# A change to a kernel

A Trainium2 kernel in raw Bass. Each change is traced through the code before it is run; then its result is given, and at the end why.

## The kernel

This version passes the check below. Parts that the changes do not touch are left out, as marked.

~~~python
import concourse.bass as bass
from concourse import mybir
import numpy as np
from collections import namedtuple
from contextlib import ExitStack, contextmanager
F32 = mybir.dt.float32
I32 = mybir.dt.int32
ALU = mybir.AluOpType
ACT = mybir.ActivationFunctionType
AX = mybir.AxisListType
MAX_OVER_PARTITIONS = bass.bass_isa.ReduceOp.max
P = 128
F = 128
H = 4
C = F // H
HID = 2 * F
ED = 32
R = 8
T = 8
STACK = P // 32
GE = T * P
# ... lines 22 to 27 stand in the diff
ONE, AS = F, F + 1
TAB = AS + 2 * H
SUMS = AS + H
EPS = 1e-5
SOFTMAX_EPS = 1e-16
SLOPE = 0.2
SPREAD = 20.0
BIG = 3.0e38
Shapes = namedtuple("Shapes", "N E NT NP NW NG NB NBATCH BN units")
Unit = namedtuple("Unit", "u first tiles after at")
def shapes_of(n, e):
# ... lines 39 to 44 left out
def units_of(n, e, nt, ng):
# ... lines 46 to 50 left out
    units, first, at = [], 0, -APART
    for u, m in enumerate(sizes):
        end = (first + m) * P
        after = ng - 1 if end >= n else min(ng - 1, -(-(end + SLACK) * e // (n * GE)) - 1)
        at = max(after, at + APART)
        units.append(Unit(u, first, m, after, at))
        first += m
    return tuple(units)
def least_bases(sh):
    need = np.zeros(sh.NG, np.float32)
    for unit in sh.units:
        need[unit.after + 1:] = (unit.first + unit.tiles) * P
    return need
def wait(eng, sem, value):
# ... lines 65 to 70 stand in the diff
    return (sh.NBATCH + 1 - k) // 2
def sweep(eng, sh, stages):
    def at(n, parity):
        for fn, lag in stages:
            if not isinstance(n, int) or 0 <= n - lag < sh.NBATCH:
                fn(n - lag, (parity - lag) % 2)
    peeled = min(3, sh.NBATCH)
    for n in range(peeled):
        at(n, n % 2)
    if sh.NBATCH > peeled:
        with eng.Fori(1, (sh.NBATCH - 1) // 2) as j:
            for step in (1, 2):
                at(j * 2 + step, step % 2)
    if max(lag for _, lag in stages) == 1:
        at(sh.NBATCH, sh.NBATCH % 2)
class Net:
    def __init__(self, nc, ctx, sh, ins, out):
        self.nc, self.ctx, self.sh, self.ins, self.out = nc, ctx, sh, ins, out
        self.phases = 0
        def sb(name, shape, dt=F32):
            return ctx.enter_context(nc.sbuf_tensor(name, shape, dt))
# ... lines 92 to 95 left out
        self.src_i = sb("src_i", [P, sh.NG, T], I32)
        self.rel_i = sb("rel_i", [P, sh.NG, T], I32)
        self.reld = sb("reld_all", [P, sh.NG, T])
# ... lines 99 to 107 left out
        self.fast_base = sb("fast_base", [P, sh.NG])
        self.slow_base = sb("slow_base", [P, sh.NT])
        self.base_i = sb("base_i", [1, sh.NG], I32)
        self.fits = sb("fits", [1, 1], I32)
        self.narrow = sb("narrow", [1, 1], I32)
        def dram(name, shape, dt=F32):
            return nc.dram_tensor(name, shape, dt, kind="Internal").ap()
        self.gat_table = dram("gat_table", (sh.NP, TAB))
        self.adc_table = dram("adc_table", (sh.NW, 2 * H))
        self.mlp_table = dram("mlp_table", (sh.NP, HID))
        self.rel_table = dram("rel_table", (sh.NP * R, F))
        self.rel_index = dram("rel_index", (P, sh.NG, T), I32)
# ... lines 120 to 132 left out
        def sb(name, shape, dt=F32):
            return ctx.enter_context(nc.sbuf_tensor(name + tag, shape, dt))
# ... lines 135 to 145 left out
def one_tile(buf, t):
    return buf[:, bass.ds(t, 1), :].rearrange("p t f -> p (t f)")
# ... lines 148 to 178 left out
def normalise_on_act(nc, sh, out, buf, scale, shift, i):
    for t in range(sh.NB):
        tile = i * sh.NB + t
        last = nc.scalar.activation(one_tile(out, tile), one_tile(buf, tile), ACT.Identity,
                                    scale=scale[:, bass.ds(tile, 1)], bias=shift[:, bass.ds(tile, 1)])
    return last
def normalise_on_dve(nc, sh, out, buf, scale, shift, i):
    for t in range(sh.NB):
        tile = i * sh.NB + t
        last = nc.vector.tensor_scalar(one_tile(out, tile), one_tile(buf, tile), scale[:, bass.ds(tile, 1)],
                                       shift[:, bass.ds(tile, 1)], ALU.mult, ALU.add)
    return last
def prepare(net):
    nc, sh, a = net.nc, net.sh, net.ins
# ... lines 193 to 195 left out
    with phase(net, names) as s:
# ... lines 197 to 210 left out
        dst_i = s.sb("dst_i", [P, sh.NG, T], I32)
        src_i = net.src_i
        typ_i = s.sb("typ_i", [P, sh.NG, T], I32)
        rel = net.reld
        base_row = s.sb("base_row", [1, sh.NG])
        worst = s.sb("worst", [P, 2])
        worst_all = s.sb("worst_all", [P, 1])
        need = s.sb("need", [1, sh.NG])
        early = s.sb("early", [1, 2])
        slow_i = s.sb("slow_i", [P, sh.NT], I32)
# ... lines 221 to 226 left out
        def _(sp):
# ... lines 228 to 250 left out
            with nc.allow_non_contiguous_dma(reason="small weights, once"):
                for to, of in loads:
                    sp.dma_start(to, of).then_inc(s.loaded, 16)
# ... lines 254 to 259 left out
        def _(dve):
# ... lines 261 to 304 left out
            nc.vector.tensor_copy(net.fast_base[:, :], pb[:, 0:sh.NG])
            nc.vector.tensor_copy(net.gat_row[:, :, :], pr[:, 0:2 * TAB].rearrange("p (l c) -> p l c", l=2))
            dve.drain()
            nc.vector.tensor_tensor(rel[:, :, :], dst_i[:, :, :], tiled(net.fast_base[:, :], sh.NG, T), ALU.subtract)
# ... lines 309 to 328 left out
        def _(pe):
# ... lines 330 to 338 left out
            nc.tensor.matmul(pb[:, 0:sh.NG], net.ones_row[:, :], base_row[:, :], start=True, stop=True).then_inc(s.check_copied, 1)
def halves(sh):
    return [slice(0, 4), slice(4, sh.NB)]
def turn_nodes(net, s, xb, xt, px):
    nc, sh = net.nc, net.sh
    def stage(i, k):
        wait(nc.gpsimd, s.x_turned, i - 1)
        nc.gpsimd.sem_inc(s.pool_passed, 1)
        nc.gpsimd.tensor_copy(xb[:, k, :, :], net.x[:, bass.ds(i * sh.NB, sh.NB), :]).then_inc(s.x_staged, 1)
# ... lines 348 to 358 left out
def gat_tables(net, layer, keep_self):
    nc, sh = net.nc, net.sh
    names = ["pool_passed", "x_staged", "x_turned", "xt_ready", "product", "half_product", "evacuated", "tab_done", "kept", "stored0", "stored1",
             "bound", "bound_all", "adc_done", "adc_stored", "zero_done", "sp_passed"]
    with phase(net, names) as s:
# ... lines 364 to 374 left out
        table = net.gat_table.rearrange("(t p) c -> p t c", p=P)
# ... lines 376 to 378 left out
        def _(act):
            def keep(i, k):
                act.wait_ge(s.tab_done, i + 1)
                nc.scalar.copy(net.h_self[:, bass.ds(i * sh.NB, sh.NB), :], tab[:, k, :, 0:F]).then_inc(s.kept, 1)
            sweep(act, sh, [(copy, 0)] + ([(keep, 1)] if keep_self else []))
        @s.block.tensor
        def _(pe):
            def multiply(i, k):
                pe.wait_ge(s.xt_ready, i + 1)
                for q, half in enumerate(halves(sh)):
# ... lines 389 to 395 left out
        def _(dve):
            nc.vector.memset(zeros[:, :], 0.0)
            dve.drain().then_inc(s.zero_done, 1)
            def evacuate(i, k):
# ... lines 400 to 402 left out
                for q, half in enumerate(halves(sh)):
# ... lines 404 to 406 left out
                nc.vector.tensor_copy(net.att[:, bass.ds(i * sh.NB, sh.NB), :], tab[:, k, :, AS:TAB])
# ... lines 408 to 432 left out
        def _(sp):
            def store(i, k):
                sp.wait_ge(s.tab_done, i + 1)
                sp.sem_inc(s.sp_passed, 1)
                sp.dma_start(table[:, bass.ds(i * sh.NB, sh.NB), :], tab[:, k, :, :]).then_inc(stored[k], 16)
            sp.wait_ge(s.zero_done, 1)
            sp.dma_start(net.adc_table[sh.NP:sh.NW, :], zeros[:, :]).then_inc(s.adc_stored, 16)
            sweep(sp, sh, [(store, 0)])
            sp.wait_ge(s.adc_done, 1)
            sp.dma_start(net.adc_table[0:sh.NP, :].rearrange("(t p) c -> p t c", p=P), net.adc[:, :, :]).then_inc(s.adc_stored, 16)
# ... lines 443 to 445 left out
def segment_max(net, keep_self):
    nc, sh, a = net.nc, net.sh, net.ins
    names = ["started", "loaded", "gathered", "spread_over", "head_done", "c_done", "c_stored", "sp_passed",
             "pool_passed", "dve_passed"]
    with phase(net, names) as s:
        idx = s.sb("idx", [P, T], I32)
        drow = s.sb("drow", [P, GE], I32)
        rows = s.sb("rows", [P, T, TAB])
# ... lines 454 to 460 left out
        def where_wide(eng, body):
            narrow = eng.value_load(net.narrow[0:1, 0:1], min_val=0, max_val=1)
            with eng.If(narrow == 0):
                body()
        @s.block.sync
        def _(sp):
            def body():
                with sp.Fori(0, sh.NG) as g:
                    wait(sp, s.head_done, g * H)
                    sp.sem_inc(s.sp_passed, 1)
                    sp.dma_start(idx[:, :], a["src_cols"][bass.ds(g, 1), :, :].rearrange("g p t -> p (g t)")).then_inc(s.loaded, 16)
                    sp.dma_start(drow[:, :], a["dst_rows"][bass.ds(g, 1), :].rearrange("g e -> (g e)").partition_broadcast(P)).then_inc(s.loaded, 16)
                sp.wait_ge(s.c_done, 1)
                sp.dma_start(net.adc_table[0:sh.NP, :].rearrange("(t p) c -> p t c", p=P), net.adc[:, :, :]).then_inc(s.c_stored, 16)
# ... lines 475 to 477 left out
        def _(pool):
            def body():
                with pool.Fori(0, sh.NG) as g:
                    pool.wait_ge(s.loaded, (g + 1) * 32)
                    pool.sem_inc(s.pool_passed, 1)
                    for t in range(T):
                        pool.indirect_dma_start(
                            out=rows[:, t, :], out_offset=None, in_=net.gat_table[:, :],
                            in_offset=bass.IndirectOffsetOnAxis(ap=idx[:, t:t + 1], axis=0),
                        ).then_inc(s.gathered, 16)
            where_wide(pool, body)
        @s.block.tensor
        def _(pe):
            def body():
                with pe.Fori(0, sh.NG) as g:
                    pe.wait_ge(s.gathered, (g + 1) * 16 * T)
                    for h in range(H):
                        wait(pe, s.head_done, g * H + h)
                        for t in range(T):
                            last = nc.tensor.matmul(p_as[:, t * P:(t + 1) * P], rows[:, t, AS + h:AS + h + 1].broadcast_to([P, P]),
# ... lines 498 to 501 left out
        def _(dve):
            def body():
                nc.vector.memset(most[:, :, :], -BIG)
                dve.drain()
                with dve.Fori(0, sh.NG) as g:
                    dve.wait_ge(s.loaded, (g + 1) * 32)
                    for h in range(H):
                        dve.wait_ge(s.spread_over, g * H + h + 1)
                        dve.sem_inc(s.dve_passed, 1)
                        with dve.Fori(0, sh.NT) as k:
                            nc.vector.tensor_tensor(iota_base[:, :], net.iota_col[:, :], net.slow_base[:, bass.ds(k, 1)], ALU.add)
# ... lines 513 to 519 left out
                            nc.vector.tensor_tensor(most[:, bass.ds(k, 1), h], most[:, bass.ds(k, 1), h], best[:, :], ALU.max)
# ... lines 521 to 534 left out
def run_units(sh, step, pieces):
    for fn, lag in pieces:
        for unit in sh.units:
            if unit.at + lag == step:
                fn(unit)
def drive(sh, stages, pieces):
    most = max([lag for _, lag in stages] + [lag for _, lag in pieces] + [0])
    for step in range(max(sh.NG, sh.units[-1].at + 1) + most):
        for stage, lag in stages:
            if 0 <= step - lag < sh.NG:
                stage(step - lag)
        run_units(sh, step, pieces)
def drive_units(sh, pieces):
    for unit in sh.units:
        for fn, _ in pieces:
            fn(unit)
def slow_visits(eng, sh, each_group, each_window):
    with eng.Fori(0, sh.NG) as g:
        if each_group is not None:
            each_group(g)
        if each_window is not None:
            with eng.Fori(0, sh.NT) as k:
                each_window(g * sh.NT + k, k)
def pick(eng, net, fast, slow):
# ... lines 559 to 561 left out
    fits = eng.value_load(net.fits[0:1, 0:1], min_val=0, max_val=1)
    with eng.If(fits == 1):
        fast()
    with eng.Else():
        slow()
def window(eng, net, g):
    return eng.value_load(net.base_i[0:1, g:g + 1], min_val=0, max_val=net.sh.NP - 1)
def columns(unit):
    return slice(unit.first * P, (unit.first + unit.tiles) * P)
def tiles_of(unit):
    return slice(unit.first, unit.first + unit.tiles)
# ... lines 573 to 589 left out
def refine(nc, scale, shift, work, m):
    dve = nc.vector
    mean2, square, var = work[:, 0, 0:m], work[:, 2, 0:m], work[:, 3, 0:m]
    dve.tensor_tensor(square, scale[:, 0:m], scale[:, 0:m], ALU.mult)
    dve.drain()
    dve.scalar_tensor_tensor(square, square, -0.5, var, ALU.mult, ALU.mult)
    dve.drain()
    dve.scalar_tensor_tensor(scale[:, 0:m], square, 1.5, scale[:, 0:m], ALU.add, ALU.mult)
    dve.drain()
    dve.scalar_tensor_tensor(shift[:, 0:m], mean2, -0.5, scale[:, 0:m], ALU.mult, ALU.mult)
# ... lines 600 to 606 stand in the diff
    with phase(net, names, ["gathered"], RING, ["operands_in"], HALF) as s:
# ... lines 608 to 613 stand in the diff
        adw = s.sb("adw", [P, HALF, 2 * H])
        hot_t = s.sb("hot_t", [P, 2, GE])
        z = s.sb("z", [P, 2, T * H])
        z2 = s.sb("z2", [P, 2, T * H])
        sums = s.sb("sums", [P, 2, SUMS])
        six = s.sb("six", [P, UNIT, 6])
        work = s.sb("work", [P, 4, UNIT])
        scale = s.sb("scale", [P, UNIT])
        shift = s.sb("shift", [P, UNIT])
        rd = s.sb("rd", [P, UNIT, H])
# ... lines 624 to 645 left out
        table = net.mlp_table.rearrange("(t p) c -> p t c", p=P)
# ... lines 647 to 649 left out
        def all_added(unit, fast):
            return unit.after + 1 if fast else sh.NG * sh.NT
        @s.block.sync
        def _(sp):
            def load(n):
                half = n % HALF
                wait(sp, s.turned_onehot, n - HALF + 1)
                wait(sp, s.adc_gathered, n - HALF + 1)
                first = window(sp, net, n)
                sp.dma_start(drow[:, half, :], a["dst_rows"][n:n + 1, :].rearrange("g e -> (g e)").partition_broadcast(P)).then_inc(s.operands_in[half], 16)
                sp.dma_start(adw[:, half, :], net.adc_table[bass.ds(first, P), :]).then_inc(s.operands_in[half], 16)
            def store_table(unit):
                sp.wait_ge(s.tab_done, unit.u + 1)
                sp.dma_start(table[:, tiles_of(unit), :], tab[:, unit.u % 2, 0:unit.tiles, :]).then_inc(stored[unit.u % 2], 16)
# ... lines 664 to 669 stand in the diff
                sp.dma_start(drow[:, 0, :], a["dst_rows"][bass.ds(g, 1), :].rearrange("g e -> (g e)").partition_broadcast(P)).then_inc(s.index_in, 16)
                sp.wait_ge(s.added, (g + 1) * sh.NT)
                sp.sem_inc(s.sp_passed, 1)
            pieces = [(store_out if last else store_table, 9 + HALF)]
            if last:
                for k, name in enumerate(("bias", "gamma", "beta")):
                    sp.dma_start(vec[:, k, :], a[f"L3_gnn_{name}"].partition_broadcast(P)).then_inc(s.weights_in, 16)
            else:
# ... lines 678 to 684 stand in the diff
            pick(sp, net, fast, slow)
            for k in range(2):
                wait(sp, stored[k], 16 * len(sh.units[k::2]))
        @s.block.gpsimd
# ... lines 689 to 695 stand in the diff
                    ).then_inc(s.gathered[n % RING], 16)
            def gather_slow(g):
                pool.wait_ge(s.index_in, (g + 1) * 48)
                pool.sem_inc(s.pool_passed, 1)
                for t in range(T):
                    pool.indirect_dma_start(
                        out=rows[:, 0, t, :], out_offset=None, in_=net.gat_table[:, :],
                        in_offset=bass.IndirectOffsetOnAxis(ap=idx[:, t:t + 1], axis=0),
                    ).then_inc(s.gathered[0], 16)
            def fast():
                drive(sh, [(gather, 0)], [])
# ... lines 707 to 710 left out
        def _(dve):
            def by_head(ap):
                return ap.rearrange("p t (h c) -> p t h c", c=C)
            def one_hot(n):
# ... lines 715 to 717 left out
                wait(dve, s.summed, n - HALF + 1)
                nc.vector.tensor_tensor(hot[:, half, :, :], tiled(net.reld[:, n, :], T, P), over_tiles(p_iota, T, P), ALU.is_equal).then_inc(s.onehot, 1)
                wait(dve, s.adc_gathered, n - 1)
# ... lines 721 to 723 left out
                nc.vector.tensor_tensor(hot_t[:, k, :], drow[:, half, :], p_base.broadcast_to([P, GE]), ALU.is_equal).then_inc(s.turned_onehot, 1)
            def leaky(k, given):
                zk = z[:, k, :].rearrange("p (t h) -> p t h", h=H)
                z2k = z2[:, k, :].rearrange("p (t h) -> p t h", h=H)
                nc.vector.tensor_tensor(zk, given, p_adc[k][:, :, 0:H], ALU.add)
                dve.drain()
                nc.vector.scalar_tensor_tensor(z2[:, k, :], z[:, k, :], SLOPE, z[:, k, :], ALU.mult, ALU.max)
                dve.drain()
                nc.vector.tensor_tensor(zk, z2k, p_adc[k][:, :, H:2 * H], ALU.subtract)
                dve.drain()
# ... lines 734 to 740 stand in the diff
                dve.wait_ge(s.weights_ready, n + 1)
                hr = rows[:, n % RING, :, 0:F].rearrange("p t (h c) -> p t h c", c=C)
                wt = p_weight[:, n % 2, :, :].unsqueeze(3).broadcast_to([P, T, H, C])
                nc.vector.tensor_tensor(hr, hr, wt, ALU.mult).then_inc(s.messages, 1)
            def add(n):
                first = window(dve, net, n)
                dve.wait_ge(s.sums_turned, n + 1)
                part, dpart = net.acc[:, 0, bass.ds(first, P)], net.den[:, bass.ds(first, P)]
                nc.vector.tensor_tensor(part, part, p_turn[:, 0:P], ALU.add)
                nc.vector.tensor_tensor(dpart, dpart, p_turn[0:1 + H, P:2 * P], ALU.add)
# ... lines 751 to 802 left out
            def evacuate(unit):
# ... lines 804 to 806 left out
                for t in range(0, m, 2):
                    some = slice(t, min(t + 2, m))
                    nc.vector.tensor_tensor(tab[:, unit.u % 2, some, :], ph[t // 2][:, 0:some.stop - t, :], over_tiles(b1[:, :], some.stop - t, HID), ALU.add)
                dve.drain().then_inc(s.tab_done, 1)
            def slow_group(g):
                dve.wait_ge(s.index_in, (g + 1) * 48)
                dve.wait_ge(s.gathered[0], (g + 1) * 16 * T)
                dve.sem_inc(s.dve_passed, 1)
                nc.vector.tensor_copy(rows[:, 1, :, ONE], rows[:, 0, :, ONE])
            def slow_window(v, k):
                base = net.slow_base[:, bass.ds(k, 1)]
# ... lines 818 to 824 left out
                dve.drain().then_inc(s.turned_onehot, 1)
                dve.wait_ge(s.adc_gathered, v + 1)
                leaky(0, rows[:, 0, :, AS:AS + H])
                dve.wait_ge(s.weights_ready, v + 1)
                hr = [rows[:, q, :, 0:F].rearrange("p t (h c) -> p t h c", c=C) for q in range(2)]
# ... lines 830 to 833 left out
                part, dpart = net.acc[:, 0, bass.ds(k * P, P)], net.den[:, bass.ds(k * P, P)]
# ... lines 835 to 838 left out
            dve.wait_ge(s.weights_in, 16 * LOADS)
# ... lines 840 to 848 left out
            else:
# ... lines 850 to 856 left out
                dve.drain().then_inc(s.w_done, 1)
            dve.drain().then_inc(s.always, 1)
            pieces = [(divide, 4), (factors, 5)]
            pieces += [(residual, 6), (outer_factors, 7)] if last else [(evacuate, 8)]
            def fast():
                drive(sh, [(logits, 1), (one_hot, 0), (weigh, 1), (add, 2)], pieces)
            def slow():
                slow_visits(dve, sh, slow_group, slow_window)
                drive_units(sh, pieces)
            pick(dve, net, fast, slow)
        @s.block.scalar
        def _(act):
            def weights(n):
                k = n % 2
                act.wait_ge(s.logits, n + 1)
                wait(act, s.messages, n - 1)
                zk = z[:, k, :].rearrange("p (t h) -> p t h", h=H)
                nc.scalar.activation(rows[:, n % RING, :, AS:AS + H], zk, ACT.Exp)
                nc.scalar.activation(p_weight[:, k, :, :], zk, ACT.Exp).then_inc(s.weights_ready, 1)
            def copy_sums(n):
                act.wait_ge(s.summed, n + 1)
# ... lines 878 to 899 left out
            def slow_window(v, k):
                act.wait_ge(s.logits, v + 1)
                act.sem_inc(s.act_passed, 1)
                zk = z[:, 0, :].rearrange("p (t h) -> p t h", h=H)
                nc.scalar.activation(rows[:, 1, :, AS:AS + H], zk, ACT.Exp)
                nc.scalar.activation(p_weight[:, 0, :, :], zk, ACT.Exp).then_inc(s.weights_ready, 1)
                act.wait_ge(s.summed, v + 1)
                nc.scalar.copy(sums[:, 0, :], p_sum[:, 0:SUMS]).then_inc(s.sums_copied, 1)
            if last:
                act.wait_ge(s.self_logits, 1)
                nc.scalar.activation(e[:, :, :], e[:, :, :], ACT.Exp).then_inc(s.self_weights, 1)
                pieces = [(root, 4), (inner_normalise, 5), (outer_root, 6), (normalise, 7)]
            else:
                pieces = [(root, 4), (normalise, 5), (copy_x, 6)]
            def fast():
                drive(sh, [(weights, 1), (copy_sums, 1)], pieces)
            def slow():
                slow_visits(act, sh, None, slow_window)
                drive_units(sh, pieces)
            pick(act, net, fast, slow)
        @s.block.tensor
        def _(pe):
            def spread_adc(n):
                k, half = n % 2, n % HALF
                pe.wait_ge(s.turned_onehot, n + 1)
                pe.wait_ge(s.operands_in[half], (n // HALF + 1) * 32)
                wait(pe, s.logits, n - 1)
                for t in range(T):
                    end = nc.tensor.matmul(p_adc[k][:, t, 0:2 * H], hot_t[:, k, t * P:(t + 1) * P], adw[:, half, :], start=True, stop=True)
                end.then_inc(s.adc_gathered, 1)
            def add_up(n):
                pe.wait_ge(s.messages, n + 1)
                wait(pe, s.sums_copied, n)
                for t in range(T):
                    end = nc.tensor.matmul(p_sum[:, 0:SUMS], hot[:, n % HALF, t, :], rows[:, n % RING, t, 0:SUMS], start=(t == 0), stop=(t == T - 1))
                end.then_inc(s.summed, 1)
# ... lines 936 to 940 left out
            def turn_sums(unit, fast):
                pe.wait_ge(s.added, all_added(unit, fast))
                wait(pe, s.normed if last else s.tab_done, unit.u)
                for t in range(unit.tiles):
                    cols = slice((unit.first + t) * P, (unit.first + t + 1) * P)
# ... lines 946 to 958 left out
            def slow_window(v, k):
                pe.wait_ge(s.turned_onehot, v + 1)
                for t in range(T):
                    end = nc.tensor.matmul(p_adc[0][:, t, 0:2 * H], hot_t[:, 0, t * P:(t + 1) * P], net.adc[:, bass.ds(k, 1), :].rearrange("p t h -> p (t h)"), start=True, stop=True)
                end.then_inc(s.adc_gathered, 1)
                pe.wait_ge(s.messages, v + 1)
                for t in range(T):
                    end = nc.tensor.matmul(p_sum[:, 0:SUMS], hot[:, 0, t, :], rows[:, 1, t, 0:SUMS], start=(t == 0), stop=(t == T - 1))
                end.then_inc(s.summed, 1)
# ... lines 968 to 970 left out
            def pieces(fast):
                rest = [] if last else [(turn_x, 6), (multiply, 7)]
                return [(lambda unit: turn_sums(unit, fast), 3)] + rest
            def fast():
                drive(sh, [(turn, 2), (spread_adc, 0), (add_up, 1)], pieces(True))
            def slow():
                slow_visits(pe, sh, None, slow_window)
                drive_units(sh, pieces(False))
            pe.wait_ge(s.always, 1)
            if not last:
                pe.wait_ge(s.w_done, 1)
            pick(pe, net, fast, slow)
def rel_pass(net):
    nc, sh, a = net.nc, net.sh, net.ins
    names = ["always", "weights_in", "onehot", "summed", "added", "index_in", "pool_passed", "sp_passed", "dve_passed", "act_passed", "pe_passed",
             "x_turned", "xt_ready", "node_product", "variance", "rooted", "factors", "normed", "new_turned", "new_ready", "tab_product",
             "tab_done", "kept", "stored0", "stored1", "bound", "bound_all", "adc_done", "adc_stored", "zero_done"]
    with phase(net, names, ["gathered"], RING) as s:
        idx = s.sb("idx", [P, T], I32)
        dsts = s.sb("dsts", [P, T], I32)
        reld = s.sb("reld", [P, T])
        rows = s.sb("rows", [P, RING, T, F])
# ... lines 993 to 1011 left out
        table = net.gat_table.rearrange("(t p) c -> p t c", p=P)
        stored = [s.stored0, s.stored1]
        @s.block.sync
        def _(sp):
            def load_slow(g):
                sp.dma_start(idx[:, :], net.rel_index[:, bass.ds(g, 1), :].rearrange("p g t -> p (g t)")).then_inc(s.index_in, 16)
                sp.dma_start(dsts[:, :], a["dst_cols"][bass.ds(g, 1), :, :].rearrange("g p t -> p (g t)")).then_inc(s.index_in, 16)
                sp.wait_ge(s.added, (g + 1) * sh.NT)
                sp.sem_inc(s.sp_passed, 1)
            def store(unit):
                sp.wait_ge(s.tab_done, unit.u + 1)
                sp.dma_start(table[:, tiles_of(unit), :], tab[:, unit.u % 2, 0:unit.tiles, :]).then_inc(stored[unit.u % 2], 16)
            sp.dma_start(lw[:, :], a["L2_gnn_loop_weight"]).then_inc(s.weights_in, 16)
            sp.wait_ge(s.zero_done, 1)
            sp.dma_start(net.adc_table[sh.NP:sh.NW, :], zeros[:, :]).then_inc(s.adc_stored, 16)
# ... lines 1027 to 1033 left out
            sp.dma_start(net.adc_table[0:sh.NP, :].rearrange("(t p) c -> p t c", p=P), net.adc[:, :, :]).then_inc(s.adc_stored, 16)
# ... lines 1035 to 1038 left out
        def _(pool):
            def gather(n):
                wait(pool, s.summed, n - RING + 1)
                for t in range(T):
                    pool.indirect_dma_start(
                        out=rows[:, n % RING, t, :], out_offset=None, in_=net.rel_table[:, :],
                        in_offset=bass.IndirectOffsetOnAxis(ap=net.rel_i[:, n, t:t + 1], axis=0),
                    ).then_inc(s.gathered[n % RING], 16)
            def gather_slow(g):
                pool.wait_ge(s.index_in, (g + 1) * 32)
                pool.sem_inc(s.pool_passed, 1)
                for t in range(T):
                    pool.indirect_dma_start(
                        out=rows[:, 0, t, :], out_offset=None, in_=net.rel_table[:, :],
                        in_offset=bass.IndirectOffsetOnAxis(ap=idx[:, t:t + 1], axis=0),
                    ).then_inc(s.gathered[0], 16)
# ... lines 1055 to 1062 left out
        def _(dve):
            def one_hot(n):
                wait(dve, s.summed, n - HALF + 1)
                nc.vector.tensor_tensor(hot[:, n % HALF, :, :], tiled(net.reld[:, n, :], T, P), over_tiles(p_iota[:, :], T, P), ALU.is_equal).then_inc(s.onehot, 1)
            def add(n):
                first = window(dve, net, n)
                dve.wait_ge(s.summed, n + 1)
# ... lines 1070 to 1086 left out
            def evacuate(unit):
# ... lines 1088 to 1091 left out
                for t in range(0, m, 2):
                    some = slice(t, min(t + 2, m))
# ... lines 1094 to 1096 left out
            def slow_group(g):
                dve.wait_ge(s.index_in, (g + 1) * 32)
                dve.wait_ge(s.gathered[0], (g + 1) * 16 * T)
                dve.sem_inc(s.dve_passed, 1)
            def slow_window(v, k):
# ... lines 1102 to 1104 left out
                dve.drain().then_inc(s.onehot, 1)
                dve.wait_ge(s.summed, v + 1)
# ... lines 1107 to 1112 left out
            dve.drain().then_inc(s.always, 1)
            pieces = [(residual, 4), (factors, 5), (evacuate, 8)]
# ... lines 1115 to 1137 left out
        def _(act):
# ... lines 1139 to 1158 left out
            pieces = [(copy_x, 2), (root, 4), (normalise, 5), (copy_new, 6), (keep, 8)]
            act.wait_ge(s.always, 1)
# ... lines 1161 to 1166 left out
        def _(pe):
            def add_up(n):
                pe.wait_ge(s.onehot, n + 1)
                pe.wait_ge(s.gathered[n % RING], (n // RING + 1) * 16 * T)
# ... lines 1171 to 1173 left out
                end.then_inc(s.summed, 1)
# ... lines 1175 to 1179 left out
            def multiply(unit, fast):
                pe.wait_ge(s.added, unit.after + 1 if fast else sh.NG * sh.NT)
# ... lines 1182 to 1199 left out
            def slow_window(v, k):
                pe.wait_ge(s.onehot, v + 1)
                for t in range(T):
                    end = nc.tensor.matmul(p_sum[0][:, 0:P], rows[:, 0, t, :], hot[:, 0, t, :], start=(t == 0), stop=(t == T - 1))
                end.then_inc(s.summed, 1)
            def pieces(fast):
# ... lines 1206 to 1211 left out
            pe.wait_ge(s.always, 1)
            pe.wait_ge(s.weights_in, 16)
            pick(pe, net, fast, slow)
def mlp_pass(net):
    nc, sh, a = net.nc, net.sh, net.ins
    names = ["always", "weights_in", "onehot", "onehot_rest", "summed", "added", "edge_product", "pre", "deviation",
             "scaled", "hidden", "w1e_zero", "index_in", "pool_passed", "sp_passed", "dve_passed", "act_passed", "pe_passed"]
    with phase(net, names, ["gathered"], RING, ["operands_in"], HALF) as s:
# ... lines 1220 to 1222 left out
        rows = s.sb("rows", [P, RING, T, HID])
# ... lines 1224 to 1239 left out
        def _(sp):
            def load(n):
# ... lines 1242 to 1244 left out
            def load_slow(g):
                sp.dma_start(idx[:, :], a["src_cols"][bass.ds(g, 1), :, :].rearrange("g p t -> p (g t)")).then_inc(s.index_in, 16)
                sp.dma_start(dsts[:, :], a["dst_cols"][bass.ds(g, 1), :, :].rearrange("g p t -> p (g t)")).then_inc(s.index_in, 16)
                sp.dma_start(eat[:, 0, :, :], a["edge_t"][bass.ds(g, 1), :, :, :].rearrange("g k h e -> k (g h) e")).then_inc(s.index_in, 16)
# ... lines 1249 to 1251 left out
            for j in range(STACK):
                sp.dma_start(w1e[j * ED:(j + 1) * ED, j, :], a["L1_gnn_W1"][F:F + ED, :]).then_inc(s.weights_in, 16)
            sp.dma_start(gamma[:, :], a["L1_gnn_g1"].partition_broadcast(P)).then_inc(s.weights_in, 16)
            sp.dma_start(beta[:, :], a["L1_gnn_be1"].partition_broadcast(P)).then_inc(s.weights_in, 16)
# ... lines 1256 to 1261 left out
        def _(pool):
            def gather(n):
                wait(pool, s.summed, n - RING + 1)
                for t in range(T):
# ... lines 1266 to 1268 left out
                    ).then_inc(s.gathered[n % RING], 16)
            def gather_slow(g):
                pool.wait_ge(s.index_in, (g + 1) * 48)
                pool.sem_inc(s.pool_passed, 1)
                for t in range(T):
# ... lines 1274 to 1276 left out
                    ).then_inc(s.gathered[0], 16)
# ... lines 1278 to 1283 left out
        def _(dve):
            def one_hot(n):
                wait(dve, s.summed, n - HALF + 1)
                nc.vector.tensor_tensor(hot[:, n % HALF, 0:by_dve, :], tiled(net.reld[:, n, 0:by_dve], by_dve, P), over_tiles(p_iota[:, :], by_dve, P), ALU.is_equal).then_inc(s.onehot, 1)
            def add_product(slot, done):
                for half in range(2):
                    dve.wait_ge(s.edge_product, done + half + 1)
                    tt = slice(half * T // 2, (half + 1) * T // 2)
                    nc.vector.tensor_tensor(rows[:, slot, tt, :], rows[:, slot, tt, :], p_pre[half][:, :, :], ALU.add).then_inc(s.pre, 1)
            def affine(slot):
# ... lines 1294 to 1298 left out
                nc.vector.tensor_tensor(rows[:, slot, :, :], rows[:, slot, :, :], over_tiles(p_affine[:, 1, :], T, HID), ALU.add).then_inc(s.scaled, 1)
            def pre(n):
                dve.wait_ge(s.gathered[n % RING], (n // RING + 1) * 16 * T)
# ... lines 1302 to 1305 left out
            def add(n):
                first = window(dve, net, n)
                dve.wait_ge(s.summed, n + 1)
# ... lines 1309 to 1311 left out
            def slow_group(g):
                dve.wait_ge(s.index_in, (g + 1) * 48)
                dve.wait_ge(s.gathered[0], (g + 1) * 16 * T)
# ... lines 1315 to 1317 left out
            def slow_window(v, k):
# ... lines 1319 to 1321 left out
                dve.drain().then_inc(s.onehot, 1)
                dve.wait_ge(s.summed, v + 1)
# ... lines 1324 to 1331 left out
            dve.wait_ge(s.weights_in, 16 * (STACK + 2))
# ... lines 1333 to 1343 left out
            dve.drain().then_inc(s.always, 1)
# ... lines 1345 to 1350 left out
        def _(act):
# ... lines 1352 to 1358 left out
            def square(n):
                wait(act, s.scaled, n - RING + 1)
                squares(n % RING, 2 * n)
            def one_hot(n):
                act.wait_ge(s.onehot, n + 1)
# ... lines 1364 to 1369 left out
            def gelu(n):
                act.wait_ge(s.scaled, n + 1)
                nc.scalar.activation(rows[:, n % RING, :, :], rows[:, n % RING, :, :], ACT.Gelu).then_inc(s.hidden, 1)
            def slow_group(g):
# ... lines 1374 to 1376 left out
                nc.scalar.activation(rows[:, 0, :, :], rows[:, 0, :, :], ACT.Gelu).then_inc(s.hidden, 1)
# ... lines 1378 to 1383 left out
        def _(pe):
# ... lines 1385 to 1393 left out
            def add_up(n):
# ... lines 1395 to 1398 left out
                for b in range(2):
                    for t in range(T):
                        end = nc.tensor.matmul(p_sum[k][:, b, :], rows[:, n % RING, t, b * F:(b + 1) * F], hot[:, half, t, :], start=(t == 0), stop=(t == T - 1))
                end.then_inc(s.summed, 1)
# ... lines 1403 to 1408 left out
            def slow_window(v, k):
                pe.wait_ge(s.onehot, v + 1)
                for b in range(2):
                    for t in range(T):
                        end = nc.tensor.matmul(p_sum[0][:, b, :], rows[:, 0, t, b * F:(b + 1) * F], hot[:, 0, t, :], start=(t == 0), stop=(t == T - 1))
                end.then_inc(s.summed, 1)
            def fast():
                drive(sh, [(edges, 0), (add_up, 2)], [])
            def slow():
                slow_visits(pe, sh, slow_group, slow_window)
            pe.wait_ge(s.always, 1)
            pick(pe, net, fast, slow)
def mlp_finish(net):
    nc, sh, a = net.nc, net.sh, net.ins
    names = ["w_in", "w2_turned", "w2_copied", "w2u", "w2u_ready", "pool_passed", "x_staged", "x_turned", "sums_staged", "xt_ready", "product", "read",
             "variance", "rooted", "normed", "scaled", "activated", "factors", "act_passed"]
    with phase(net, names) as s:
# ... lines 1426 to 1445 left out
        def _(sp):
            for to, of in [(w2[:, :, :], a["L1_gnn_W2"].rearrange("(k p) o -> p k o", p=P)),
# ... lines 1448 to 1452 left out
                sp.dma_start(to, of).then_inc(s.w_in, 16)
# ... lines 1454 to 1457 left out
        def _(act):
            def stage_sums(i, k):
                wait(act, s.product, i - 1)
                for b in range(2):
                    nc.scalar.copy(sums[:, k, b, :, :], net.acc[:, b, bass.ds(i * sh.BN, sh.BN)].rearrange("p (t n) -> p t n", n=P))
# ... lines 1463 to 1466 left out
            def gelu(i, k):
                act.wait_ge(s.scaled, i + 1)
                act.sem_inc(s.act_passed, 1)
                nc.scalar.activation(o[:, bass.ds(i * nb, nb), :], o[:, bass.ds(i * nb, nb), :], ACT.Gelu).then_inc(s.activated, 1)
# ... lines 1471 to 1498 left out
        def _(dve):
            def join(i, k):
                tiles = bass.ds(i * nb, nb)
# ... lines 1502 to 1504 left out
                for t in range(nb):
                    tile = one_tile(o, i * nb + t)
                    nc.vector.scalar_tensor_tensor(tile, w2u[:, 2, :], net.degree[:, bass.ds(i * nb + t, 1)], tile, ALU.mult, ALU.add)
                dve.drain()
                moments(nc, sh, six, o, i)
            def affine(i, k):
                tiles = bass.ds(i * nb, nb)
# ... lines 1512 to 1516 left out
            def residual(i, k):
                tiles = bass.ds(i * nb, nb)
# ... lines 1519 to 1537 left out
def rel_tables(net):
    nc, sh, a = net.nc, net.sh, net.ins
# ... lines 1540 to 1542 left out
    with phase(net, names) as s:
# ... lines 1544 to 1560 left out
        table = net.rel_table.rearrange("(t p r) f -> t p (r f)", p=P, r=R)
# ... lines 1562 to 1565 left out
        def _(pool):
            def stage(i, k):
                wait(pool, s.x_turned, i - 1)
                pool.sem_inc(s.pool_passed, 1)
                nc.gpsimd.tensor_copy(xb[:, k, :, :], net.x[:, bass.ds(i * sh.NB, sh.NB), :]).then_inc(s.x_staged, 1)
# ... lines 1571 to 1591 left out
        def _(pe):
# ... lines 1593 to 1598 left out
            def multiply(i, k):
# ... lines 1600 to 1604 left out
                for t in range(sh.NB):
                    j = bank(k, t)
                    wait(pe, s.read, i * sh.NB + t - 1)
                    for q in range(2):
                        four = slice(4 * q, 4 * q + 4)
# ... lines 1610 to 1646 left out
        def _(sp):
            def store(i, k):
                for t in range(sh.NB):
# ... lines 1650 to 1652 left out
                    sp.dma_start(table[bass.ds(i * sh.NB + t, 1), :, :].rearrange("t p c -> p (t c)"),
                                 tab[:, k, t, :, :].rearrange("p r f -> p (r f)")).then_inc(stored[k], 16)
            for to, of in [(w[:, :, :], a["L2_gnn_W"].rearrange("r i o -> i r o")),
# ... lines 1656 to 1658 left out
                sp.dma_start(to, of).then_inc(s.w_in, 16)
# ... lines 1660 to 1662 left out
def build(nc, sh, ins, out, only=None):
    with ExitStack() as ctx:
        net = Net(nc, ctx, sh, ins, out)
        net.only = only
        prepare(net)
        gat_tables(net, 0, keep_self=False)
        segment_max(net, keep_self=False)
# ... lines 1670 to 1673 left out
        net.h_self = ctx.enter_context(nc.sbuf_tensor("h_self", [P, sh.NT, F], F32))
        rel_pass(net)
        segment_max(net, keep_self=True)
        gat_pass(net, 1)
WEIGHTS = ["L0_gnn_coeffs_t", "L0_gnn_lin_weight", "L0_gnn_lin_bias", "L0_gnn_att_src", "L0_gnn_att_dst",
# ... lines 1679 to 1682 left out
def layout(sh, inputs):
    def padded(a, n, fill):
        out = np.full((n,) + a.shape[1:], fill, a.dtype)
        out[:a.shape[0]] = a
        return out
    arrays = {k: np.ascontiguousarray(inputs[k]) for k in WEIGHTS}
    ep = sh.NG * GE
    src, dst, typ = (padded(np.asarray(inputs[k]), ep, fill) for k, fill in
                     (("src", sh.N), ("dst", sh.N), ("edge_type_8", 0)))
    edge = padded(np.asarray(inputs["edge_attr_32"]), ep, 0)
    arrays["x"] = padded(np.asarray(inputs["x"]), sh.NP, 0)
    for name, v in (("src", src), ("dst", dst), ("type", typ)):
# ... lines 1695 to 1700 stand in the diff
    arrays["edge_t"] = np.ascontiguousarray(edge).reshape(sh.NG, STACK * ED, T // STACK, P)
    arrays["least_bases"] = least_bases(sh)
    arrays["window_starts"] = np.arange(sh.NT, dtype=np.int32) * P
    arrays["ident"] = np.eye(P, dtype=np.float32)
    arrays["iota"] = np.arange(P, dtype=np.float32)
    arrays["ones"] = np.ones(P, dtype=np.float32)
    arrays["heads"] = np.kron(np.eye(H), np.ones((C, 1))).astype(np.float32)
    return arrays
def program(nc, inputs, only=None):
    sh = shapes_of(inputs["x"].shape[0], inputs["src"].shape[0])
    arrays, aps = {}, {}
    for name, v in layout(sh, inputs).items():
        arrays[f"in_{name}"] = v
        aps[name] = nc.dram_tensor(f"in_{name}", v.shape, mybir.dt.from_np(v.dtype), kind="ExternalInput").ap()
    out = nc.dram_tensor("out", (sh.NP, F), F32, kind="ExternalOutput").ap()
    build(nc, sh, aps, out, only)
    return arrays
def kernel(**inputs):
# ... lines 1719 to 1721 left out
    arrays = program(nc, inputs)
    r = run_bass_kernel_spmd(nc, [arrays], core_ids=[0])
    return r.results[0]["out"][:inputs["x"].shape[0]]
~~~

## The check

Each version is built for the chip and then run in the instruction-level simulator with its race detector on. The run must end, and the outputs must be finite and agree with the reference within bounds. A version can fail by a data race, a semaphore race, a deadlock, NaN or inf, wrong values, a read of memory that it has not written, or a refusal by the build. The simulator fills memory that was never written with NaN and refuses most reads of bytes that still belong to an earlier tile. The race detector takes semaphore waits and drains, with what follows from them, as order. Queue order serves between TensorE's matmuls and transposes, except in the row-tile case below; on another engine it does not order a compute instruction's write after an earlier compute instruction's read, whatever the distance. It also counts as data races, when nothing orders them, two engines on one PSUM bank and 32-partition quadrant, reads included; two matmuls from different row tiles of one tiling mode into one bank and quadrant; and two Pool instructions in which different Q7 cores both read or both write the same 16 partitions, the cores being counted from each operand's start partition. A wait on an engine's compute instruction covers its earlier compute instructions. Most reads of SBUF or PSUM bytes last written under another tensor's name are refused, padding included.

## Change 1, to the kernel above

~~~diff
--- before.py
+++ after.py
@@ -22,6 +22,8 @@
 HOT_ON_ACT = 3
 RING = 8
 HALF = 4
+ROW_EVERY = 8
+AT_ONCE = 32
 UNIT = 4
 SLACK = 64
 APART = 5
@@ -65,6 +67,32 @@
     if isinstance(value, int) and value <= 0:
         return
     eng.wait_ge(sem, value)
+def by_rows(n):
+    return n % ROW_EVERY == ROW_EVERY - 1
+def row_chunks(sh, step):
+    return [(step + ahead, q) for q, ahead in enumerate((2, 1, 0, 0)) if step + ahead < sh.NG and by_rows(step + ahead)]
+def wait_rows(eng, s, n):
+    eng.wait_ge(s.gathered[n % RING], (n // RING + 1) * 16 * (T - 1) if by_rows(n) else (n // RING + 1) * 16 * T)
+    if by_rows(n):
+        visit = n // ROW_EVERY
+        eng.wait_ge([s.by_row0, s.by_row1][visit % 2], (visit // 2 + 1) * 16 * P)
+def load_row_index(sp, a, s, idx_row, visit):
+    tile = (visit * ROW_EVERY + ROW_EVERY - 1) * T + T - 1
+    sp.dma_start(idx_row[0:1, visit % 2, :], a["src_rows"][tile:tile + 1, :]).then_inc([s.row_index0, s.row_index1][visit % 2], 16)
+def fetch_rows(nc, sp, sh, a, s, idx_row, rows, table, step):
+    for n, q in row_chunks(sh, step):
+        visit = n // ROW_EVERY
+        if q == 0:
+            wait(sp, s.summed, n - RING + 1)
+            if n + ROW_EVERY < sh.NG:
+                load_row_index(sp, a, s, idx_row, visit + 1)
+            sp.wait_ge([s.row_index0, s.row_index1][visit % 2], (visit // 2 + 1) * 16)
+        some = slice(q * AT_ONCE, (q + 1) * AT_ONCE)
+        _, at = nc.values_load_multi_w_load_instructions(idx_row[0:1, visit % 2, some], engines=[mybir.EngineType.SP], min_val=0,
+                                                         max_val=sh.NP - 1, skip_runtime_bounds_check_because="a node of the table")
+        for j, v in enumerate(at):
+            p = q * AT_ONCE + j
+            sp.dma_start(rows[p:p + 1, n % RING, T - 1, :], table[bass.ds(v, 1), :]).then_inc([s.by_row0, s.by_row1][visit % 2], 16)
 def uses_before(i, k):
     return (i - k) // 2
 def uses_of(sh, k):
@@ -600,7 +628,7 @@
 def gat_pass(net, layer):
     nc, sh, a = net.nc, net.sh, net.ins
     last = layer == 1
-    names = ["always", "weights_in", "w_done", "onehot", "turned_onehot", "adc_gathered", "logits", "weights_ready",
+    names = ["always", "row_index0", "row_index1", "by_row0", "by_row1", "weights_in", "w_done", "onehot", "turned_onehot", "adc_gathered", "logits", "weights_ready",
              "messages", "summed", "sums_copied", "sums_turned", "added", "index_in", "pool_passed", "sp_passed", "dve_passed", "act_passed", "pe_passed",
              "node_sums", "variance", "rooted", "factors", "inner_normed", "normed", "x_turned", "xt_ready", "node_product", "tab_done",
              "stored0", "stored1", "self_logits", "self_weights"]
@@ -608,6 +636,7 @@
         idx = s.sb("idx", [P, T], I32)
         dsts = s.sb("dsts", [P, T], I32)
         reld = s.sb("reld", [P, T])
+        idx_row = s.sb("idx_row", [1, 2, P], I32)
         rows = s.sb("rows", [P, RING, T, TAB])
         hot = s.sb("hot", [P, HALF, T, P])
         drow = s.sb("drow", [P, HALF, GE], I32)
@@ -664,6 +693,8 @@
             def store_out(unit):
                 sp.wait_ge(s.normed, unit.u + 1)
                 sp.dma_start(out[:, tiles_of(unit), :], net.x[:, tiles_of(unit), :]).then_inc(stored[unit.u % 2], 16)
+            def fetch(step):
+                fetch_rows(nc, sp, sh, a, s, idx_row, rows, net.gat_table, step)
             def load_slow(g):
                 sp.dma_start(idx[:, :], a["src_cols"][bass.ds(g, 1), :, :].rearrange("g p t -> p (g t)")).then_inc(s.index_in, 16)
                 sp.dma_start(dsts[:, :], a["dst_cols"][bass.ds(g, 1), :, :].rearrange("g p t -> p (g t)")).then_inc(s.index_in, 16)
@@ -678,7 +709,8 @@
                 sp.dma_start(w1x[:, :], a["L1_gnn_W1"][0:F, :]).then_inc(s.weights_in, 16)
                 sp.dma_start(b1[:, :], a["L1_gnn_b1"].partition_broadcast(P)).then_inc(s.weights_in, 16)
             def fast():
-                drive(sh, [(load, 0)], pieces)
+                load_row_index(sp, a, s, idx_row, 0)
+                drive(sh, [(load, 0), (fetch, 0)], pieces)
             def slow():
                 slow_visits(sp, sh, load_slow, None)
                 drive_units(sh, pieces)
@@ -689,7 +721,7 @@
         def _(pool):
             def gather(n):
                 wait(pool, s.summed, n - RING + 1)
-                for t in range(T):
+                for t in range(T - 1 if by_rows(n) else T):
                     pool.indirect_dma_start(
                         out=rows[:, n % RING, t, :], out_offset=None, in_=net.gat_table[:, :],
                         in_offset=bass.IndirectOffsetOnAxis(ap=net.src_i[:, n, t:t + 1], axis=0),
@@ -734,7 +766,7 @@
                 nc.vector.tensor_scalar(z[:, k, :], z[:, k, :], 0.0, None, ALU.min).then_inc(s.logits, 1)
             def logits(n):
                 dve.wait_ge(s.adc_gathered, n + 1)
-                dve.wait_ge(s.gathered[n % RING], (n // RING + 1) * 16 * T)
+                wait_rows(dve, s, n)
                 wait(dve, s.weights_ready, n - 1)
                 leaky(n % 2, rows[:, n % RING, :, AS:AS + H])
             def weigh(n):
@@ -1695,6 +1727,7 @@
         arrays[name + "_all"] = np.ascontiguousarray(v.reshape(sh.NG, T, P).transpose(2, 0, 1))
     for name, v in (("src_cols", src), ("dst_cols", dst)):
         arrays[name] = np.ascontiguousarray(v.reshape(sh.NG, T, P).transpose(0, 2, 1))
+    arrays["src_rows"] = np.ascontiguousarray(src.reshape(sh.NG * T, P))
     arrays["dst_rows"] = dst.reshape(sh.NG, GE)
     arrays["dst_first"] = np.ascontiguousarray(dst[::GE])
     edge = edge.reshape(sh.NG, T // STACK, STACK, P, ED).transpose(0, 2, 4, 1, 3)
~~~

### Trace

1. The diff, hunk by hunk.
   - Constants `ROW_EVERY = 8` and `AT_ONCE = 32`.
   - New helpers `by_rows`, `row_chunks`, `wait_rows`, `load_row_index` and `fetch_rows`. They touch `idx_row`, `rows[:, n % RING, T - 1, :]` and semaphores `row_index0/1`, `by_row0/1`, `gathered`, `summed`.
   - `gat_pass` gains four semaphore names and a `[1, 2, P]` I32 tensor `idx_row`.
   - SP gains the stage `fetch`, with `load_row_index(..., 0)` ahead of `drive`.
   - Pool's `gather` issues 7 indirect DMAs instead of 8 on by-row groups.
   - DVE's `logits` calls `wait_rows`.
   - `layout` adds the input `src_rows`.

2. Which groups and slots? `by_rows(n)` holds for n = 7, 15, 23 and so on. With RING = 8 every such n has slot 7, and slot 7 has no other group. So `gathered[7]` grows by 16·7 = 112 per visit: 112 for n = 7, 224 for n = 15. `wait_rows` waits for `(n // RING + 1) * 16 * (T - 1)`, the same 112 and 224. Other slots keep 128 per visit. The counts agree.

3. Are all 128 rows of column T−1 fetched? `enumerate((2, 1, 0, 0))` gives q=0 at step n−2, q=1 at n−1, and q=2 and q=3 at step n. For n = 7 these are steps 5, 6, 7, 7. Each chunk runs p = 32q to 32q+31, so 0 to 127 are written once each. For the last by-row group n ≤ NG−1, step n is inside the drive range, and no chunk is cut. Each DMA adds 16, which gives 2048 per visit, and the wait is `(visit // 2 + 1) * 16 * P`: visit 0 needs by_row0 ≥ 2048, visit 1 by_row1 ≥ 2048, visit 2 by_row0 ≥ 4096.

4. Are the indices right? The old gather used `src_i[p, n, t]`, from `v.reshape(sh.NG, T, P).transpose(2, 0, 1)`, that is `src[(n*T+t)*P+p]`. The new tile is `(visit*8+7)*8+7`, which is n·T+T−1, a row of `src.reshape(sh.NG * T, P)`. For visit 0 it is row 63. The same node reaches the same partition. The row is `TAB` = 137 floats on both sides of the DMA.

5. Could the first index load run past the input? It needs NG ≥ 8, because row 63 must exist. The sizes are not printed; later loads are guarded by `n + ROW_EVERY < sh.NG`. With ring depth 8 and units spread by APART, a smaller NG would be odd, but no printed line fixes it. This remains a small risk.

6. Is `idx_row` read before it lands? Visit 0's load is issued before `drive`, and at q=0 SP waits `row_index0 >= 16`; q=1 to 3 follow that wait on the same sequencer. Visit 1 is loaded at n = 7 into half 1 and waited as `row_index1 >= 16` at n = 15. The Trainium skill says only the full 16 means that all the data landed, and two DMAs in flight on one semaphore are the danger. Visit 2's increment on `row_index0` is issued after visit 0's wait, so only one is in flight per semaphore.

7. Is `idx_row` overwritten while still being read? At n = 15 the load for visit 2 writes half 0, which visit 0's register loads read. Before it stands `wait(sp, s.summed, n - RING + 1)`, which is summed ≥ 8. `add_up(7)` waits `messages` 8, DVE's `weigh(7)` follows `logits(7)`, and that waited for all 128 row DMAs of visit 0. Each of those DMAs was issued with a register from those reads. The chain from the reads back to SP is therefore closed. For n = 7 the wait is 0 and half 1 is untouched.

8. Does a row DMA overwrite slot 7 too soon? At n = 15 SP has passed summed ≥ 8, so PE has read group 7. ACT's write of columns AS onward precedes `weights_ready`, which `weigh` waits for before it signals `messages`; DVE's in-place product precedes `messages` as well. PE waits for that, so all three users are covered. Pool writes t = 0 to 6, disjoint bytes.

9. Do the readers see the rows? The first reader is `leaky(n % 2, rows[:, n % RING, :, AS:AS + H])`, after `wait_rows`. ACT waits `logits`, PE waits `messages`, so both follow. No bytes of column T−1 are left unwritten.

10. Can a `by_row` wait be met by other increments? by_row0's visit 2 DMAs (n = 23) are issued after summed ≥ 16, which follows `add_up(7)` and thus DVE's wait for 2048. No later increment can meet an earlier wait. The last visit's DMAs are all waited for by DVE.

11. Can SP's new wait close a cycle? At step 13 SP waits for summed ≥ 8, produced at PE step 8. That needs SP's `load` up to about 8 and `fetch` up to step 7, all issued before. For group 7 the last chunks come after `load(7)`, which waits for turned_onehot 4 and adc_gathered 4, made at steps up to 3. DVE first needs the rows at step 8. `store_table` at `unit.at + 13` uses work of step at+8, and its fetches were issued by then. A later `tab` reuse, two units on, comes at least 10 steps later, at+18 against at+13. Nothing waits in a circle.

12. Are the operands legal? A register-indexed DRAM source on SP already appears as `net.adc_table[bass.ds(first, P), :]`; the destination is static, on one partition. 32 registers are loaded per chunk. The Trainium skill does not say how many SP has, and the builder's allocation is not printed. `max_val=sh.NP - 1` bounds the same nodes that the gather uses. Padding is `sh.N`, as it was for the gather.

13. Space and semaphores? `idx_row` costs 1024 bytes per partition; the total cannot be formed. The pass has 37 named semaphores plus 8 and 4, or 49, against the 256 on the core, of which some are reserved.

14. Does the slow path stay intact? `load_row_index` and `fetch` are only in `fast`; `gather_slow` still takes all T columns, and DVE's slow wait is 16·T on `gathered[0]`.

15. Weighing: no fault was found. The riskiest new access is the reload of an `idx_row` half beside the SP register reads; `wait(sp, s.summed, n - RING + 1)` closes it. What remains open is register space, SBUF space and a small NG, all on unseen lines. The forecast is a pass.

Verdict before the run: it passes the check (chance of passing: 80 in 100).

### Result

The version passed the check. It also gave the right result on a Trainium2 chip.

## Why change 1 passed

A near version deadlocked:

~~~text
DeadlockException: Deadlock detected!
simulate(): machine quiescent with 5 timeline(s) still parked — deadlock:
  The program has branches, so an instruction said to be still to come may never run.
  Core 0: DVE is stuck at I-21709 (EventSemaphore, just before kernel.py:760): by_row0_4 (Sem103) is 13824 and must be >= 14336. Everything found on this core that adds to it has run; SP I-14246 (DMACopy, kernel.py:95) is the last in program order.
[cut]
~~~

From that version to this one:

~~~diff
--- before.py
+++ after.py
@@ -71,5 +71,5 @@
     return n % ROW_EVERY == ROW_EVERY - 1
 def row_chunks(sh, step):
-    return [(step + 2 - q, q) for q in range(P // AT_ONCE) if 0 <= step + 2 - q < sh.NG and by_rows(step + 2 - q)]
+    return [(step + ahead, q) for q, ahead in enumerate((2, 1, 0, 0)) if step + ahead < sh.NG and by_rows(step + ahead)]
 def wait_rows(eng, s, n):
     eng.wait_ge(s.gathered[n % RING], (n // RING + 1) * 16 * (T - 1) if by_rows(n) else (n // RING + 1) * 16 * T)
~~~

The fragile place is the last by-row group. `drive` calls a stage only where `0 <= step - lag < sh.NG`. So `fetch`, with lag 0, is never called at step NG, although the SP loop runs further for its unit pieces.

The near version issued chunk q of group n at step n−2+q, which puts q=3 at step n+1. Its message shows `by_row0_4` at 13824 where DVE needed 14336. The target is 7 · 2048, the seventh even visit, so visit 12 and n = 103. The shortfall is 512 = 32 · 16, exactly one chunk of `AT_ONCE` row DMAs. That fits NG = 104, where step 104 is cut and rows 96 to 127 are never fetched. No other adder remains, as the message says.

In this version `enumerate((2, 1, 0, 0))` puts q=2 and q=3 both at step n, which is at most NG−1. All four chunks are therefore issued, and the wait for `(visit // 2 + 1) * 16 * P` is met. The rule comes from the code: work issued by a stage must fall on a step for which `drive` still calls it. Reuse of slot 7 and of `idx_row` is held by `wait(sp, s.summed, n - RING + 1)`.

The trace in hindsight. The forecast was right. Step 3 decided it: it placed the chunks at steps 5, 6, 7, 7 for n = 7 and checked that for the last group "no chunk is cut". That is the point where the near version failed. Step 15 instead named the `idx_row` reload as the riskiest access; steps 6 and 7 close that one.



Step 5 left a small NG open; the message's 14336 implies a group 103, so NG is at least 104 and tile 63 exists. Step 12 rested on unprinted register allocation and step 13 on an unformed space total; the pass settles that both were accepted by the build.

To carry over. When a stage issues part of a group's work at an offset step, check the last group against the driver's bound on calls to that stage, and count that every increment the waiter needs is still issued.
